# A change to a kernel

A Trainium2 kernel in raw Bass. Each change is traced through the code before it is run; then its result is given, and at the end why.

## The inputs

The reference program's inputs, by name, type and shape:

~~~text
x: float32 [16, 128, 128]
ctx_1024: float32 [16, 128, 128]
mask_BxS2_bf1: bool [16, 128]
L0_xattn_W_Q: float32 [128, 128]
L0_xattn_W_K: float32 [128, 128]
L0_xattn_W_V: float32 [128, 128]
L0_xattn_W_O: float32 [128, 128]
L0_ffn_rhs: float32 [128, 128]
L1_xattn_Wq: float32 [128, 128]
L1_xattn_bq: float32 [128]
L1_xattn_Wk: float32 [128, 128]
L1_xattn_bk: float32 [128]
L1_xattn_Wv: float32 [128, 128]
L1_xattn_bv: float32 [128]
L1_xattn_Wo: float32 [128, 128]
L1_xattn_bo: float32 [128]
L1_ffn_router_w: float32 [128, 8]
L1_ffn_w_gate: float32 [8, 128, 64]
L1_ffn_w_up: float32 [8, 128, 64]
L1_ffn_w_down: float32 [8, 64, 128]
L1_ffn_ws_gate: float32 [128, 128]
L1_ffn_ws_up: float32 [128, 128]
L1_ffn_ws_down: float32 [128, 128]
~~~

## The kernel

This version passes the check below. Parts that the changes do not touch are left out, as marked.

~~~python
from contextlib import ExitStack
import numpy as np
import concourse.bass as bass
from concourse import mybir
F32 = mybir.dt.float32
F32R = mybir.dt.float32r
BF16 = mybir.dt.bfloat16
U8 = mybir.dt.uint8
ALU = mybir.AluOpType
ACT = mybir.ActivationFunctionType
AX = mybir.AxisListType
B, S, D = 16, 128, 128
GB = 4
# ... lines 14 to 17 left out
NE, FE, FS = 8, 64, 128
NC = NE * FE // 128
# ... lines 20 to 25 left out
PACK = [("ident", 128), ("wq0", 128), ("wk0", 128), ("wv01", 256), ("mask0", 4), ("mask1", 4),
        ("bq1", 1), ("bk1", 1), ("bv1", 1), ("wo0", 128), ("rhsT", 128), ("wq1", 128), ("wk1", 128), ("wo1", 128),
        ("bo1", 128), ("maskM", 4), ("tri", 64), ("rowM", GB * 4),
# ... lines 29 to 38 left out
BANK_USES = {
# ... lines 40 to 47 left out
BANK_OF = {use: bank for bank, uses in BANK_USES.items() for use in uses}
def upto(g, use):
    uses = BANK_USES[BANK_OF[use]]
# ... lines 51 to 56 left out
def build(nc, x_d, ctx_d, mask_d, pack_d, out_d):
    with ExitStack() as stack:
# ... lines 59 to 63 left out
        def const(name):
            return pack[:, COL[name][0]:COL[name][1]]
        ident, mask0, mask1, maskM = const("ident"), const("mask0"), const("mask1"), const("maskM")
        down = const("down").rearrange("p (c d) -> p c d", c=NB)
# ... lines 68 to 70 left out
        routerH, routerL = sb("routerH", [128, NE], F32R), sb("routerL", [128, NE], F32R)
# ... lines 72 to 130 left out
        tke, tkp, rank, Wt = (sb(n, [128, GB, NE]) for n in ("tke", "tkp", "rank", "Wt"))
        ge, gt, gmix = (sb(n, [128, GB, NE, NE]) for n in ("ge", "gt", "gmix"))
# ... lines 133 to 136 left out
        bank = {"A0": psA[:, 0:512], "A1": psA[:, 512:1024]}
        for n in ("C0", "C1", "C2", "C3", "D", "O"):
            bank[n] = stack.enter_context(nc.psum_tensor("ps" + n, [128, 512], F32))[:, :]
# ... lines 140 to 149 left out
        ln = [{n: sem(f"ln{i}_{n}") for n in ("stats", "mv", "var", "rstd", "shift", "out")} for i in range(4)]
# ... lines 151 to 161 left out
        tks = {n: sem("tk_" + n) for n in ("max", "exp", "sum", "rec", "p", "gt", "ge", "mix", "max2", "rank", "w")}
# ... lines 163 to 176 left out
        def has_next(g):
            return not (isinstance(g, int) and g == NG - 1)
        @block.sync
        def _(sp):
# ... lines 181 to 208 left out
            def queries_in(g, b):
                if b == 0:
                    sp.wait_ge(q_written, 48 * g + 48)
                if b >= 2:
                    use = f"s{4 * b - 5}"
                    sp.wait_ge(full[BANK_OF[use]], upto(g, use))
# ... lines 215 to 224 left out
            for i, end in enumerate(SPLITS):
                sp.dma_start(pack[:, at:end], pack_d[:, at:end]).then_inc(s_pack[i], 16)
                at = end
# ... lines 228 to 230 left out
            def stage_a(g):
                keys_out(g)
                if has_next(g):
                    load_ctx(g + 1)
                keys_in(g)
                if has_next(g):
# ... lines 237 to 247 left out
                queries_in(m, 3)
                store(m)
            skewed(sp, stage_a, both, stage_c)
            sp.wait_ge(s_out, 16 * NG + 1)
        @block.gpsimd
        def _(pool):
            p = nc.gpsimd
            p.memset(nhalf[:], -0.5).then_inc(zeroed, 1)
            def zeros():
                p.memset(ones[:], 1.0).then_inc(cst["ones"], 1)
                for t in (Kg0, Vm0, VS1, negM1, MX, lgs, Wx, Qg1, QS1):
                    a = t[:]
                    p.memset(a.bitcast(F32) if a.dtype == F32R else a, 0.0).then_inc(zeroed, 1)
                p.memset(y3[:], 0.0).then_inc(s_out, 1)
            def rstd(i, g):
                pool.wait_ge(ln[i]["var"], g + 1)
                p.tensor_tensor(lnrs[i][:], lnve[i][:], nhalf[:], ALU.pow).then_inc(ln[i]["rstd"], 1)
            def masks(g):
                pool.wait_ge(mk["row"], g + 1)
                wait(pool, mk["fill"], g * GB)
                p.tensor_tensor(omk[:], ones[:].unsqueeze(1).to_broadcast([128, GB, 128]), mrow[:], ALU.subtract)
                p.tensor_tensor(mdiag[:], mrow[:], ident.unsqueeze(1).to_broadcast([128, GB, 128]),
                                ALU.mult).then_inc(mk["diag"], 1)
            def headsum(g, b):
                n = GB * g + b
                pool.wait_ge(exp0, n + 1)
                e = E0[b % 2]
                if b >= 2 or not first_group(g):
                    pool.wait_ge(hrec_ready, n - 1)
                p.tensor_tensor(hs[:, 0:4], e[:, 0:4], e[:, 4:8], ALU.add).then_inc(hs_step, 1)
                pool.wait_ge(hs_step, 2 * n + 1)
                p.tensor_tensor(hs[:, 4:6], hs[:, 0:2], hs[:, 2:4], ALU.add).then_inc(hs_step, 1)
                pool.wait_ge(hs_step, 2 * n + 2)
                p.tensor_tensor(hsum[b % 2][:], hs[:, 4], hs[:, 5], ALU.add).then_inc(hsum_ready, 1)
            def bias_residual(g):
                pool.wait_ge(x2_ready, g + 1)
                pool.wait_ge(cst["cb"], 1)
# ... lines 285 to 294 stand in the diff
                zeros()
                pool.wait_ge(s_pack[0], 16)
                pool.wait_ge(s_pack[1], 16)
                pool.wait_ge(s_pack[2], 16)
                pool.wait_ge(zeroed, 10)
                pool.wait_ge(cst["ones"], 1)
                masks(g)
                for b in range(GB):
                    headsum(g, b)
                rstd(1, g)
                rstd(2, g)
                bias_residual(g)
                rstd(0, g + 1)
            def both(g):
                masks(g)
                for b in range(GB):
# ... lines 311 to 324 stand in the diff
            a = nc.scalar
            def wfull(use, g):
                act.wait_ge(full[BANK_OF[use]], upto(g, use))
            def normalize(i, src, g):
                act.wait_ge(ln[i]["shift"], g + 1)
                if i == 0:
                    wait(act, full["A1"], prev(g, "lnT2"))
                elif i == 1:
                    wait(act, q_int, g)
                elif i == 2:
                    act.wait_ge(full["A0"], upto(g, "lnT0"))
                for b in range(GB):
                    ins = a.activation(lnx[i][:, b], src[:, b], ACT.Identity, bias=lnnm[i][:, b:b + 1],
                                       scale=lnrs[i][:, b:b + 1])
                ins.then_inc(ln[i]["out"], 1)
            def prev(g, use):
                return 0 if first_group(g) else upto(g - 1, use)
            def a1_ln(g):
                act.wait_ge(s_x, 16 * g + 16)
                normalize(0, xin, g)
            def a1_t(g):
                wfull("lnT0", g)
                a.copy(lnT0[:], bank["A0"]).then_inc(drained["A0"], 1)
                wfull("ctxT", g)
                a.copy(ctxT[:], bank["A1"]).then_inc(drained["A1"], 1)
            def a1_q(g):
                wfull("Q0", g)
                wait(act, biased0, GB * g)
                for j in range(4):
                    ins = a.activation(Qm0[:, j], bank["A0"], ACT.Copy, scale=mask0[:, j:j + 1])
                ins.then_inc(drained["A0"], 1)
            def a1_v(g):
                wfull("V0", g)
                wait(act, av0, GB * g)
                dst = bass.AP(tensor=Vm0[:].tensor, offset=0, ap=[[GB * H0 * 32, 128], [64, GB * 4], [48, 2], [1, DH0]])
                a.copy(dst, bank["A0"].rearrange("p (n j d) -> p n j d", j=2, d=DH0)).then_inc(drained["A0"], 1)
            def a2_exp(g, b):
                n = GB * g + b
                act.wait_ge(biased0, n + 1)
                if b >= 2 or not first_group(g):
                    act.wait_ge(av0, n - 1)
                a.activation(E0[b % 2][:].rearrange("p h q -> p (h q)"), psA[:, :], ACT.Exp, scale=0.25).then_inc(exp0, 1)
# ... lines 367 to 374 left out
            def a3_k1(g):
                wfull("K1", g)
                wait(act, k_written, 48 * g)
                a.activation(Kh1[:], bank["A1"], ACT.Identity, bias=const("bk1")).then_inc(kh1_ready, 1)
# ... lines 379 to 394 left out
            def a3_q1(g):
# ... lines 396 to 398 left out
                a.activation(Qh1[:], bank["A0"], ACT.Identity, bias=const("bq1")).then_inc(qh1_ready, 1)
            def c1_exp(m, u):
                use = f"s{u}"
                wfull(use, m)
                if u == 8:
                    act.wait_ge(av_even, 2 * m + 1)
                elif u == 12:
                    act.wait_ge(full["C3"], upto(m, "AV01"))
                a.activation(E1[u // 4 % 2][:, u % 4].rearrange("p j q -> p (j q)"), bank[BANK_OF[use]], ACT.Exp,
                             scale=SCALE1).then_inc(drained[BANK_OF[use]], 1)
            def c1_out(m, half):
                use = ("AV01", "AV23")[half]
                wfull(use, m)
                a.copy(OU[:, 2 * half:2 * half + 2].rearrange("p b w q -> p (b w q)"),
                       bank[BANK_OF[use]]).then_inc(drained[BANK_OF[use]], 1)
# ... lines 414 to 421 left out
            def c2_router(m):
                wfull("lg", m)
                a.copy(lgs[0:NE, :], bank["C1"][0:NE, :]).then_inc(drained["C1"], 1)
            def c2_exp(m):
                act.wait_ge(drained["C2"], upto(m, "lgT"))
                a.activation(tke[:], tke[:], ACT.Exp).then_inc(tks["exp"], 1)
            def c2_w(m):
                wfull("WtT", m)
                a.copy(Wx[0:NE, :], bank["D"][0:NE, :]).then_inc(wxh_ready, 1)
            def c2_silu(m, i):
                wfull(f"G{i}", m)
                if i >= 2:
                    last = "U0" if i == 2 else f"W{i - 3}"
                    act.wait_ge(drained[BANK_OF[last]], upto(m, last))
                a.activation(sg[i % 2][:], bank[BANK_OF[f"G{i}"]], ACT.Silu).then_inc(drained[BANK_OF[f"G{i}"]], 1)
            act.wait_ge(s_pack[0], 16)
            a.copy(identr[:], ident).then_inc(cst["act"], 1)
            def late_constants():
                act.wait_ge(s_pack[1], 16)
                act.wait_ge(s_pack[2], 16)
                act.wait_ge(s_pack[3], 16)
                a.copy(routerH[:], const("router"))
                a.copy(guH[:].rearrange("p k c f -> p (k c f)"), raw_gu)
                a.copy(rowM[:], const("rowM"))
                a.copy(selW[:].rearrange("p c k -> p (c k)"), raw_sel).then_inc(cst["whi"], 1)
            def stage_a(g):
                a1_ln(g)
                a1_t(g)
                a1_q(g)
                act.wait_ge(zeroed, 10)
                a1_v(g)
                for b in range(GB):
                    a2_exp(g, b)
                    if b == 0:
                        late_constants()
                a3_ctx(g)
                a3_o0(g)
                a3_k1(g)
                a3_km(g)
                a3_v1(g)
                normalize(1, x1, g)
                normalize(2, x2, g)
                a3_t2(g)
                a3_q1(g)
                a1_ln(g + 1)
            def both(g):
                m = g - 1
# ... lines 469 to 482 stand in the diff
                c2_oT(m)
                a3_k1(g)
                a3_km(g)
                a3_v1(g)
                c2_ln(m)
                normalize(1, x1, g)
                c2_t(m)
                c2_router(m)
                c2_exp(m)
                c2_silu(m, 0)
                c2_silu(m, 1)
                c2_w(m)
                normalize(2, x2, g)
                c2_silu(m, 2)
# ... lines 497 to 505 stand in the diff
                    if u == 11:
                        c1_out(m, 0)
                c1_out(m, 1)
                c2_oT(m)
                c2_ln(m)
                c2_t(m)
                c2_router(m)
                c2_exp(m)
                c2_silu(m, 0)
                c2_silu(m, 1)
                c2_w(m)
                for i in range(2, NB):
                    c2_silu(m, i)
            skewed(act, stage_a, both, stage_c)
        @block.vector
        def _(dve):
            v = nc.vector
            def wfull(use, g):
                dve.wait_ge(full[BANK_OF[use]], upto(g, use))
            def stats(i, src, g):
                for b in range(GB):
                    ins = v.bn_stats(lnst[i][:, b], src[:, b])
                ins.then_inc(ln[i]["stats"], 1)
                dve.wait_ge(ln[i]["stats"], g + 1)
                v.memset(pause[:], 0.0)
                for b in range(GB):
                    ins = v.bn_aggr(lnmv[i][:, b], lnst[i][:, b])
                ins.then_inc(ln[i]["mv"], 1)
                dve.wait_ge(ln[i]["mv"], g + 1)
                v.tensor_scalar(lnve[i][:], lnmv[i][:, :, 1], EPS, None, ALU.add).then_inc(ln[i]["var"], 1)
            def shift(i, g):
                dve.wait_ge(ln[i]["rstd"], g + 1)
                v.scalar_tensor_tensor(out=lnnm[i][:], in0=lnmv[i][:, :, 0], scalar=-1.0, in1=lnrs[i][:],
                                       op0=ALU.mult, op1=ALU.mult).then_inc(ln[i]["shift"], 1)
            def a1_mask(g):
                dve.wait_ge(s_mk, 16 * g + 16)
                wait(dve, mk["diag"], g)
# ... lines 543 to 548 left out
            def a2_max(g, b):
                dve.wait_ge(scored0, GB * g + b + 1)
                v.tensor_reduce(negM0[:], psA[:, :].rearrange("p (h q) -> p q h", h=H0), AX.X, ALU.max,
                                negate=True).then_inc(m0_ready, 1)
            def a2_norm(g, b):
                n = GB * g + b
                dve.wait_ge(hsum_ready, n + 1)
                if b >= 2 or not first_group(g):
                    dve.wait_ge(attn0, n - 1)
                v.reciprocal(hrec[b % 2][:], hsum[b % 2][:]).then_inc(hrec_ready, 1)
                dve.wait_ge(hrec_ready, n + 1)
                e = E0[b % 2]
                v.tensor_tensor(e[:], e[:], hrec[b % 2][:].unsqueeze(1).to_broadcast([128, H0, S]), ALU.mult).then_inc(attn0, 1)
            def a3_fill(g):
# ... lines 563 to 569 left out
                for b in range(GB):
                    v.scalar_tensor_tensor(out=fill[:, b], in0=omk[:, b], scalar=mfill4[:, b:b + 1], in1=mdiag[:, b],
                                           op0=ALU.mult, op1=ALU.add).then_inc(mk["fill"], 1)
            def a3_sums(g):
                if not first_group(g):
                    dve.wait_ge(full["D"], upto(g - 1, "AV23"))
                dst = bass.AP(tensor=VS1[:].tensor, offset=32, ap=[[GB * H1 * 64, 128], [H1 * 64, GB], [256, 4], [65, 4]])
                src = mkeep4[:].unsqueeze(2).unsqueeze(3).to_broadcast([128, GB, 4, 4])
                v.tensor_copy(dst, src).then_inc(ones1_ready, 1)
            def a3_k1(g):
                dve.wait_ge(kh1_ready, g + 1)
                wait(dve, k_written, 48 * g)
                v.scalar_tensor_tensor(out=Kl1[:], in0=bank["A1"], scalar=const("bk1"), in1=Kh1[:].bitcast(F32),
                                       op0=ALU.add, op1=ALU.subtract).then_inc(drained["A1"], 1)
            def a3_x1(g):
                wfull("O0p", g)
                v.tensor_tensor(x1[:], bank3("A0"), xin[:], ALU.add).then_inc(drained["A0"], 1)
# ... lines 587 to 589 left out
            def a3_quant(g):
# ... lines 591 to 593 left out
                v.tensor_scalar(lscale[:], amax[:], 1e-12, INV127, ALU.max, ALU.mult).then_inc(q_scale, 1)
                dve.wait_ge(q_scale, g + 1)
                v.reciprocal(lrec[:], lscale[:]).then_inc(q_rec, 1)
                dve.wait_ge(q_rec, g + 1)
                for b in range(GB):
                    ins = v.tensor_scalar(qz[:, b], lnx[1][:, b], lrec[:, b:b + 1], MAGIC, ALU.mult, ALU.add)
                ins.then_inc(q_int, 1)
            def a3_qT(g):
                wfull("qT", g)
                v.tensor_scalar(qT[:], bank["A1"], -MAGIC, None, ALU.add).then_inc(drained["A1"], 1)
            def a3_x2(g):
                wfull("qmm", g)
                for b in range(GB):
                    ins = v.scalar_tensor_tensor(out=qres[:, b], in0=bank3("A0")[:, b], scalar=lscale[:, b:b + 1],
                                                 in1=rscale[:], op0=ALU.mult, op1=ALU.mult)
                ins.then_inc(drained["A0"], 1)
                dve.wait_ge(drained["A0"], upto(g, "qmm"))
                wait(dve, xb_ready, g)
                v.tensor_tensor(x2[:], x1[:], qres[:], ALU.add).then_inc(x2_ready, 1)
                dve.wait_ge(x2_ready, g + 1)
                stats(2, x2, g)
            def a3_q1(g):
                dve.wait_ge(qh1_ready, g + 1)
                wait(dve, q_written, 48 * g)
                v.scalar_tensor_tensor(out=Ql1[:], in0=bank["A0"], scalar=const("bq1"), in1=Qh1[:].bitcast(F32),
                                       op0=ALU.add, op1=ALU.subtract).then_inc(drained["A0"], 1)
            def b_max(m, u):
                use = f"max{u}"
                wfull(use, m)
                v.tensor_reduce(negM1[:, 4 * u:4 * u + 4], bank[BANK_OF[use]].rearrange("p (j k) -> p j k", j=4), AX.X,
                                ALU.max, negate=True).then_inc(drained[BANK_OF[use]], 1)
            def b_mx(m):
                wfull("MT", m)
                src = bank["D"][0:64, 0:128].unsqueeze(1).to_broadcast([64, 4, 128])
                v.tensor_tensor(MX[0:64], src, maskM[0:64].unsqueeze(2).to_broadcast([64, 4, 128]),
                                ALU.mult).then_inc(drained["D"], 1)
            def c2_rec(m):
                for half in range(2):
                    use = f"TO{half}"
# ... lines 633 to 641 stand in the diff
                                    Rq[:, half].unsqueeze(3).to_broadcast([128, 8, 4, DH1]),
                                    ALU.mult).then_inc(drained[BANK_OF[use]], 1)
            def c2_x3(m):
                wfull("O1p", m)
                dve.wait_ge(xb_ready, m + 1)
                v.tensor_tensor(x3[:], bank3("C3"), xb[:], ALU.add).then_inc(drained["C3"], 1)
                dve.wait_ge(drained["C3"], upto(m, "O1p"))
                stats(3, x3, m)
            def c2_t(m):
                dve.wait_ge(t3h_ready, m + 1)
                v.tensor_tensor(T3l[:], bank["C0"], T3h[:].bitcast(F32), ALU.subtract).then_inc(drained["C0"], 1)
            def c2_soft(m):
                wfull("lgT", m)
                lg = bank3("C2")[:, :, 0:NE]
                v.tensor_reduce(tk["nmax"][:], lg, AX.X, ALU.max, negate=True).then_inc(tks["max"], 1)
                dve.wait_ge(tks["max"], m + 1)
                v.tensor_tensor(tke[:], lg, tk["nmax"][:].unsqueeze(2).to_broadcast([128, GB, NE]), ALU.add)\
                    .then_inc(drained["C2"], 1)
            def c2_topk(m):
                dve.wait_ge(tks["exp"], m + 1)
                v.tensor_reduce(tk["sum"][:], tke[:], AX.X, ALU.add).then_inc(tks["sum"], 1)
                dve.wait_ge(tks["sum"], m + 1)
                v.reciprocal(tk["rec"][:], tk["sum"][:]).then_inc(tks["rec"], 1)
                dve.wait_ge(tks["rec"], m + 1)
                v.tensor_tensor(tkp[:], tke[:], tk["rec"][:].unsqueeze(2).to_broadcast([128, GB, NE]), ALU.mult)\
                    .then_inc(tks["p"], 1)
                dve.wait_ge(tks["p"], m + 1)
                pj = tkp[:].unsqueeze(2).to_broadcast([128, GB, NE, NE])
                pi = tkp[:].unsqueeze(3).to_broadcast([128, GB, NE, NE])
# ... lines 671 to 676 stand in the diff
                v.tensor_reduce(rank[:], gt[:], AX.X, ALU.add).then_inc(tks["rank"], 1)
                dve.wait_ge(tks["rank"], m + 1)
                v.scalar_tensor_tensor(out=Wt[:], in0=rank[:], scalar=TOPK - 0.5, in1=tkp[:], op0=ALU.is_lt,
                                       op1=ALU.mult).then_inc(tks["w"], 1)
            def c2_w(m):
                dve.wait_ge(wxh_ready, m + 1)
                v.tensor_tensor(Wx[32:32 + NE, :], bank["D"][0:NE, :], Wx[0:NE, :].bitcast(F32),
                                ALU.subtract).then_inc(drained["D"], 1)
            def c2_hidden(m, i):
                n = NB * m + i
                bG, bU = BANK_OF[f"G{i}"], BANK_OF[f"U{i}"]
                dve.wait_ge(drained[bG], upto(m, f"G{i}"))
                wfull(f"U{i}", m)
                if i == 0:
                    v.tensor_tensor(hid[0][:], sg[0][:], bank[bU], ALU.mult).then_inc(drained[bU], 1)
                    return
                v.tensor_tensor(sg[i % 2][:], sg[i % 2][:], bank[bU], ALU.mult).then_inc(drained[bU], 1)
                wfull(f"W{i - 1}", m)
                dve.wait_ge(drained[bU], upto(m, f"U{i}"))
                if i >= 2:
                    dve.wait_ge(down_done, n - 1)
                v.tensor_tensor(hid[i % 2][:], sg[i % 2][:], bank["D"], ALU.mult).then_inc(drained["D"], 1)
            def c2_out(m):
                dve.wait_ge(down_done, NB * m + NB)
                dve.wait_ge(s_out, 16 * m + 1)
                v.tensor_tensor(y3[:], bank3("O"), x3[:], ALU.add).then_inc(y_drained, 1)
            def setup():
                dve.wait_ge(s_mask, 16)
                v.tensor_copy(mf[:], m8[:]).then_inc(cst["mf"], 1)
                dve.wait_ge(cst["psT"], 1)
                v.tensor_copy(mcol[:], bank["C0"][:, 0:B]).then_inc(cst["mcol"], 1)
                dve.wait_ge(cst["psN"], 1)
                dve.wait_ge(cst["mcol"], 1)
                v.tensor_scalar(mtmp[:, 0], bank["C1"][:, 0:B], 1.0, None, ALU.max).then_inc(cst["mtmp"], 1)
                v.tensor_scalar(mtmp[:, 2], bank["C1"][:, 0:B], 0.5, None, ALU.is_lt).then_inc(cst["mtmp"], 1)
                dve.wait_ge(cst["mtmp"], 2)
                v.reciprocal(mtmp[:, 1], mtmp[:, 0]).then_inc(cst["mtmp"], 1)
                v.tensor_tensor(mkeep[:], mcol[:], mtmp[:, 2], ALU.add).then_inc(cst["masks"], 1)
                dve.wait_ge(cst["mtmp"], 3)
                v.tensor_tensor(mfill[:], mcol[:], mtmp[:, 1], ALU.mult).then_inc(cst["masks"], 1)
                dve.wait_ge(cst["masks"], 2)
            def setup2():
                dve.wait_ge(s_pack[1], 16)
                v.tensor_reduce(rtmp[:, 0:1], const("rhsT"), AX.X, ALU.max, apply_absolute_value=True).then_inc(cst["rq"], 1)
                dve.wait_ge(cst["rq"], 1)
                v.tensor_scalar(rtmp[:, 1:2], rtmp[:, 0:1], 1e-12, INV127, ALU.max, ALU.mult).then_inc(cst["rq"], 1)
# ... lines 723 to 725 left out
                v.tensor_scalar(rq[:, 0], const("rhsT"), rtmp[:, 2:3], MAGIC, ALU.mult, ALU.add).then_inc(cst["rq"], 1)
                v.tensor_copy(rq[:, 1], rtmp[:, 1:2].to_broadcast([128, 128])).then_inc(cst["rq"], 1)
                v.tensor_copy(y3[:, 0], const("bv1").to_broadcast([128, 128])).then_inc(cst["rq"], 1)
# ... lines 729 to 731 left out
                v.tensor_tensor(cb1[:], bank["C2"][:, 256:384], const("bo1"), ALU.add).then_inc(cst["cb"], 1)
            def setup3():
                dve.wait_ge(s_pack[2], 16)
                dve.wait_ge(cst["whi"], 1)
                v.tensor_tensor(routerL[:], const("router"), routerH[:].bitcast(F32), ALU.subtract)
                dve.wait_ge(s_pack[3], 16)
                v.tensor_tensor(guL[:].rearrange("p k c f -> p (k c f)"), raw_gu,
                                guH[:].rearrange("p k c f -> p (k c f)").bitcast(F32), ALU.subtract).then_inc(cst["wlo"], 1)
            def a1_stats(g):
                dve.wait_ge(s_x, 16 * g + 16)
                stats(0, xin, g)
            def stage_a(g):
                a1_stats(g)
                dve.wait_ge(s_pack[0], 16)
                setup()
                shift(0, g)
                a1_mask(g)
                dve.wait_ge(zeroed, 10)
                a1_k(g)
                a3_fill(g)
                a3_sums(g)
                a2_max(g, 0)
                setup2()
                for b in range(1, GB):
                    a2_max(g, b)
                    a2_norm(g, b - 1)
                a2_norm(g, GB - 1)
                a3_k1(g)
                a3_x1(g)
                a3_stats1(g)
                setup3()
                shift(1, g)
                a3_quant(g)
                a3_qT(g)
                a3_x2(g)
                shift(2, g)
                a3_q1(g)
                a1_stats(g + 1)
                shift(0, g + 1)
# ... lines 771 to 817 stand in the diff
                for u in range(16):
                    b_max(m, u)
                b_mx(m)
                c2_rec(m)
                c2_x3(m)
                shift(3, m)
                c2_t(m)
                c2_soft(m)
                c2_topk(m)
                c2_keep(m)
                c2_hidden(m, 0)
                c2_w(m)
                for i in range(1, NB):
                    c2_hidden(m, i)
                c2_out(m)
            skewed(dve, stage_a, both, stage_c)
        @block.tensor
        def _(pe):
            t = nc.tensor
            def claim(use, g):
                bk = BANK_OF[use]
                if bk in ("A0", "A1") or BANK_USES[bk].index(use) > 0:
                    wait(pe, drained[bk], upto(g, use) - 1)
                return bank[bk]
            def done(ins, use):
                ins.then_inc(full[BANK_OF[use]], 1)
            def wdrained(use, g):
                pe.wait_ge(drained[BANK_OF[use]], upto(g, use))
            def turn(use, src, g):
                ps = claim(use, g)
                for b in range(GB):
                    ins = t.transpose(ps[:, 128 * b:128 * b + 128], src[:, b], ident)
                done(ins, use)
            def project(use, w, xT, g):
                ps = claim(use, g)
                done(t.matmul(ps, w, xT, start=True, stop=True), use)
            def a1(g):
# ... lines 855 to 858 left out
            def a1_p(g):
                wdrained("lnT0", g)
                project("Q0", const("wq0"), lnT0[:], g)
                wdrained("ctxT", g)
                project("K0", const("wk0"), ctxT[:], g)
            def a1_v(g):
                ps = claim("V0", g)
                for b in range(GB):
                    ins = t.matmul(ps[:, 128 * b:128 * b + 128], ctxT[:, 128 * b:128 * b + 128], const("wv01")[:, 0:128],
                                   start=True, stop=True)
                done(ins, "V0")
            def a2_scores(g, b):
                n = GB * g + b
                if b == 0:
                    pe.wait_ge(drained["A0"], upto(g, "V0"))
                    pe.wait_ge(drained["A1"], upto(g, "K0"))
                else:
                    pe.wait_ge(exp0, n)
                cols = slice(128 * b, 128 * b + 128)
                for k in range(2):
                    ins = t.matmul(psA[:, 512 * k:512 * k + 512], Kg0[:, k, cols], Qm0[:, :, cols], start=True, stop=True)
                ins.then_inc(scored0, 1)
            def a2_bias(g, b):
                n = GB * g + b
                pe.wait_ge(m0_ready, n + 1)
                mv = negM0[:].unsqueeze(1).to_broadcast([128, 4, S])
                for k in range(2):
                    ins = t.matmul(psA[:, 512 * k:512 * k + 512], identr[:], mv, start=False, stop=True,
                                   skip_group_check=True)
                ins.then_inc(biased0, 1)
            def a2_av(g, b):
                n = GB * g + b
                pe.wait_ge(attn0, n + 1)
                if b == 0:
                    wait(pe, o0_drained, g)
                cols = slice(128 * b, 128 * b + 128)
                for j in range(2):
                    for p in range(4):
                        ins = t.matmul(bank["O"][32 * p:32 * p + 32, cols], Vm0[:, b, 2 * p + j, :], E0[b % 2][:, 2 * p + j, :],
                                       start=(j == 0), stop=(j == 1), tile_position=(0, 32 * p))
                ins.then_inc(av0, 1)
# ... lines 900 to 906 left out
            def a3_k1(g):
                wdrained("cfT", g)
                project("K1", const("wk1"), cfT[:], g)
            def a3_v1(g):
                ps = claim("V1", g)
                for b in range(GB):
                    ins = t.matmul(ps[:, 128 * b:128 * b + 128], ctxT[:, 128 * b:128 * b + 128],
                                   const("wv01")[:, 128:256], start=True, stop=True)
                done(ins, "V1")
            def a3_o0(g):
                pe.wait_ge(o0_drained, g + 1)
                ps = claim("O0p", g)
                for b in range(GB):
                    ins = t.matmul(ps[:, 128 * b:128 * b + 128], O0T[:, 128 * b:128 * b + 128], const("wo0"),
# ... lines 921 to 934 left out
            def a3_q1(g):
                wdrained("lnT2", g)
                project("Q1", const("wq1"), lnT2[:], g)
            def b_scores(m, u):
                b, G = divmod(u, 4)
                cols = slice(128 * b, 128 * b + 128)
                if u == 0:
                    pe.wait_ge(qg1_dma, 64 * m + 64)
                    pe.wait_ge(km1_ready, 4 * m + 4)
                ps = claim(f"max{u}", m)
                done(t.matmul(ps, Qg1[:, G, cols], Km1[:, :, cols], start=True, stop=True), f"max{u}")
# ... lines 946 to 950 left out
            def c1_scores(m, u):
                b, G = divmod(u, 4)
                cols = slice(128 * b, 128 * b + 128)
                if u == 0:
                    pe.wait_ge(ks1_dma, 16 * m + 16)
                    wdrained("MT", m)
                if G == 0:
                    pe.wait_ge(qs1_dma[b % 2], 128 * m + 64 * (b // 2) + 64)
                ps = claim(f"s{u}", m)
                t.matmul(ps, KS1[:, G, cols], QS1[:, b % 2, G].rearrange("r j q -> r (j q)"), start=True, stop=False)
                done(t.matmul(ps, rowM[:, u:u + 1].to_broadcast([128, 128]), MX[:].rearrange("p j q -> p (j q)"), start=False, stop=True), f"s{u}")
            def c1_av(m, b):
                for u in range(4 * b + 1, 4 * b + 4):
                    wdrained(f"s{u}", m)
                use = ("AV01", "AV23")[b // 2]
                if b == 0:
                    pe.wait_ge(ones1_ready, m + 1)
                    wdrained("V1", m)
                if b % 2 == 0:
                    claim(use, m)
                for w in range(2):
                    cols = slice(256 * (b % 2) + 128 * w, 256 * (b % 2) + 128 * w + 128)
                    for j in range(4):
                        for k in range(2):
                            G = 2 * w + k
                            ins = t.matmul(bank[BANK_OF[use]][64 * k:64 * k + 64, cols], VS1[:, b, 4 * G + j, :],
                                           E1[b % 2][:, G, j, :], start=(j == 0), stop=(j == 3), tile_position=(0, 64 * k))
                if b % 2:
                    done(ins, use)
                else:
                    ins.then_inc(av_even, 1)
            def c2_back(m, half):
                wdrained(("AV01", "AV23")[half], m)
                use = f"TO{half}"
                ps = claim(use, m)
                for n in range(4):
                    ins = t.transpose(ps[:, 128 * n:128 * n + 128], OU[:, 2 * half + n // 2, n % 2], ident)
# ... lines 988 to 992 left out
            def c2_o(m):
                wdrained("OT", m)
                ps = claim("O1p", m)
                for b in range(GB):
                    ins = t.matmul(ps[:, 128 * b:128 * b + 128], O1T[:, 128 * b:128 * b + 128], const("wo1"),
# ... lines 998 to 1006 left out
            def c2_router(m):
                wdrained("T3", m)
                ps = claim("lg", m)
                done(split_product(ps[0:NE, :], routerH[:], routerL[:]), "lg")
# ... lines 1011 to 1016 left out
            def c2_wT(m):
                pe.wait_ge(tks["w"], m + 1)
                ps = claim("WtT", m)
                for b in range(GB):
                    ins = t.transpose(ps[0:NE, 128 * b:128 * b + 128], Wt[:, b], ident)
# ... lines 1022 to 1028 left out
            def c2_w(m, i):
                if i == 1:
                    wdrained("WtT", m)
                ps = claim(f"W{i - 1}", m)
                done(t.matmul(ps, selW[:, i - 1], Wx[:], start=True, stop=True), f"W{i - 1}")
# ... lines 1034 to 1048 left out
                pe.wait_ge(cst["mcol"], 1)
                pe.wait_ge(cst["ones"], 1)
                t.matmul(bank["C1"][:, 0:B], ones[:], mcol[:], start=True, stop=True).then_inc(cst["psN"], 1)
            def setup2():
                pe.wait_ge(cst["rq"], 6)
                t.transpose(bank["C2"][:, 0:128], rq[:, 0], ident)
                t.transpose(bank["C2"][:, 128:256], rq[:, 1], ident)
                t.matmul(bank["C2"][:, 256:384], y3[:, 0], const("wo1"), start=True, stop=True).then_inc(cst["psR"], 1)
            def stage_a(g):
                setup()
                a1(g)
                a1_p(g)
                a1_v(g)
                pe.wait_ge(cst["act"], 1)
                for b in range(GB):
                    a2_scores(g, b)
                    if b == 1:
                        setup2()
                    if b > 1:
                        a2_av(g, b - 2)
                    a2_bias(g, b)
                a2_av(g, GB - 2)
                a3_ctx(g)
                a2_av(g, GB - 1)
                pe.wait_ge(s_pack[1], 16)
                a3_k1(g)
                a3_o0(g)
                a3_v1(g)
                a3_qT(g)
                a3_qmm(g)
                a3_t2(g)
                a3_q1(g)
                pe.wait_ge(cst["wlo"], 1)
            def c2_blocks(m, i):
                c2_w(m, i)
                if i + 1 < NB:
                    c2_gate(m, i + 1)
                    c2_up(m, i + 1)
# ... lines 1087 to 1117 stand in the diff
                c2_back(m, 1)
                a2_av(g, GB - 1)
                a3_k1(g)
                c2_oT(m)
                a3_o0(g)
                c2_o(m)
                a3_v1(g)
                c2_t(m)
                c2_router(m)
                c2_gate(m, 0)
                c2_lgT(m)
                a3_qT(g)
                c2_gate(m, 1)
                c2_up(m, 0)
                a3_qmm(g)
                c2_up(m, 1)
                c2_wT(m)
                c2_down(m, 0)
                c2_blocks(m, 1)
                a3_t2(g)
                c2_blocks(m, 2)
                a3_q1(g)
                c2_blocks(m, 3)
                c2_blocks(m, 4)
            def stage_c(m):
                for u in range(16):
                    b_scores(m, u)
                b_turn(m)
                for b in range(GB):
                    for u in range(4):
                        c1_scores(m, 4 * b + u)
                    if b > 0:
                        c1_av(m, b - 1)
                c2_back(m, 0)
                c1_av(m, GB - 1)
                c2_back(m, 1)
                c2_oT(m)
                c2_o(m)
# ... lines 1156 to 1168 left out
def kernel(x, ctx_1024, mask_BxS2_bf1, L0_xattn_W_Q, L0_xattn_W_K, L0_xattn_W_V, L0_xattn_W_O, L0_ffn_rhs,
# ... lines 1170 to 1175 left out
    def experts_in(w, ws):
        return np.concatenate([arr(w).transpose(1, 0, 2).reshape(D, NE * FE), arr(ws)], axis=1)
# ... lines 1178 to 1181 left out
    e8 = np.arange(NE)
    f = np.float32
    parts = {
# ... lines 1185 to 1193 left out
        "tri": np.broadcast_to((e8[None, :] < e8[:, None]).astype(f).reshape(1, NE * NE), (128, NE * NE)),
# ... lines 1195 to 1213 left out
~~~

## The check

Each version is built for the chip and then run in the instruction-level simulator with its race detector on. The run must end, and the outputs must be finite and agree with the reference within bounds. A version can fail by a data race, a semaphore race, a deadlock, NaN or inf, wrong values, a read of memory that it has not written, or a refusal by the build. The simulator fills memory that was never written with NaN and refuses most reads of bytes that still belong to an earlier tile.

## Change 1, to the kernel above

~~~diff
--- before.py
+++ after.py
@@ -285,10 +285,6 @@
                 if not first_group(g):
                     pool.wait_ge(drained["C3"], upto(g - 1, "O1p"))
                 p.tensor_tensor(xb[:], x2[:], cb1[:].unsqueeze(1).to_broadcast([128, GB, D]), ALU.add).then_inc(xb_ready, 1)
-            def mix(m):
-                pool.wait_ge(tks["ge"], m + 1)
-                tri = const("tri").rearrange("p (i j) -> p i j", i=NE).unsqueeze(1).to_broadcast([128, GB, NE, NE])
-                p.tensor_tensor(gmix[:], ge[:], tri, ALU.mult).then_inc(tks["mix"], 1)
             def stage_a(g):
                 pool.wait_ge(zeroed, 1)
                 rstd(0, g)
@@ -311,14 +307,12 @@
                     headsum(g, b)
                 rstd(3, g - 1)
                 rstd(1, g)
-                mix(g - 1)
+                if has_next(g):
+                    rstd(0, g + 1)
                 rstd(2, g)
                 bias_residual(g)
-                if has_next(g):
-                    rstd(0, g + 1)
             def stage_c(m):
                 rstd(3, m)
-                mix(m)
             skewed(pool, stage_a, both, stage_c)
         @block.scalar
         def _(act):
@@ -469,14 +463,18 @@
                 a1_t(g)
                 a1_q(g)
                 a1_v(g)
-                for b in range(GB):
-                    c1_exp(m, 4 * b)
-                    c1_exp(m, 4 * b + 1)
-                    a2_exp(g, b)
-                    c1_exp(m, 4 * b + 2)
-                    c1_exp(m, 4 * b + 3)
-                    if b == 2:
-                        c1_out(m, 0)
+                def exps(begin, end):
+                    for u in range(begin, end):
+                        c1_exp(m, u)
+                a2_exp(g, 0)
+                a2_exp(g, 1)
+                exps(0, 5)
+                a2_exp(g, 2)
+                exps(5, 10)
+                a2_exp(g, 3)
+                exps(10, 13)
+                c1_out(m, 0)
+                exps(13, 16)
                 c1_out(m, 1)
                 a3_ctx(g)
                 a3_o0(g)
@@ -497,9 +495,9 @@
                 a3_t2(g)
                 c2_silu(m, 3)
                 a3_q1(g)
-                c2_silu(m, 4)
                 if has_next(g):
                     a1_ln(g + 1)
+                c2_silu(m, 4)
             def stage_c(m):
                 for u in range(16):
                     c1_exp(m, u)
@@ -633,9 +631,6 @@
                     wfull(use, m)
                     ps = bank[BANK_OF[use]].rearrange("p (n c) -> p n c", n=8)
                     v.reciprocal(Rq[:, half], ps[:, :, 32:36]).then_inc(rec1, 1)
-                for half in range(2):
-                    use = f"TO{half}"
-                    ps = bank[BANK_OF[use]].rearrange("p (n c) -> p n c", n=8)
                     dve.wait_ge(rec1, 2 * m + half + 1)
                     out = Oq[:, 2 * half:2 * half + 2].rearrange("p b (n j d) -> p (b n) j d", j=4, d=DH1)
                     v.tensor_tensor(out, ps[:, :, 0:32].rearrange("p n (j d) -> p n j d", j=4),
@@ -671,6 +666,9 @@
                 v.tensor_tensor(gt[:], pj, pi, ALU.is_gt)
                 v.tensor_tensor(ge[:], pj, pi, ALU.is_ge).then_inc(tks["ge"], 1)
             def c2_keep(m):
+                dve.wait_ge(tks["ge"], m + 1)
+                tri = const("tri").rearrange("p (i j) -> p i j", i=NE).unsqueeze(1).to_broadcast([128, GB, NE, NE])
+                v.tensor_tensor(gmix[:], ge[:], tri, ALU.mult).then_inc(tks["mix"], 1)
                 dve.wait_ge(tks["mix"], m + 1)
                 v.tensor_tensor(gt[:], gt[:], gmix[:], ALU.max).then_inc(tks["max2"], 1)
                 dve.wait_ge(tks["max2"], m + 1)
@@ -771,47 +769,49 @@
             def both(g):
                 m = g - 1
                 a1_mask(g)
-                for u in range(4):
-                    b_max(m, u)
+                def maxima(begin, end):
+                    for u in range(begin, end):
+                        b_max(m, u)
+                maxima(0, 4)
                 a1_k(g)
-                for u in range(4, 12):
-                    b_max(m, u)
+                maxima(4, 10)
                 a2_max(g, 0)
-                for u in range(12, 16):
-                    b_max(m, u)
+                maxima(10, 16)
+                a2_max(g, 1)
                 b_mx(m)
+                a2_norm(g, 0)
+                a2_max(g, 2)
                 a3_fill(g)
-                a2_norm(g, 0)
-                for b in range(1, GB):
-                    a2_max(g, b)
-                    if b > 1:
-                        a2_norm(g, b - 1)
+                a2_norm(g, 1)
+                a2_max(g, 3)
+                a2_norm(g, 2)
                 a2_norm(g, GB - 1)
                 c2_rec(m)
+                c2_x3(m)
+                a3_x1(g)
                 a3_k1(g)
-                a3_x1(g)
-                c2_x3(m)
+                shift(3, m)
                 a3_stats1(g)
-                shift(3, m)
-                shift(1, g)
                 a3_sums(g)
                 c2_t(m)
+                shift(1, g)
+                if has_next(g):
+                    a1_stats(g + 1)
                 a3_quant(g)
                 c2_soft(m)
                 a3_qT(g)
                 c2_topk(m)
+                c2_keep(m)
                 a3_x2(g)
-                c2_keep(m)
                 c2_hidden(m, 0)
+                c2_w(m)
                 shift(2, g)
-                c2_w(m)
+                if has_next(g):
+                    shift(0, g + 1)
                 c2_hidden(m, 1)
                 c2_hidden(m, 2)
                 c2_hidden(m, 3)
                 a3_q1(g)
-                if has_next(g):
-                    a1_stats(g + 1)
-                    shift(0, g + 1)
                 c2_hidden(m, 4)
                 c2_out(m)
             def stage_c(m):
@@ -1087,31 +1087,42 @@
                 c2_down(m, i)
             def both(g):
                 m = g - 1
+                def maxima(begin, end):
+                    for u in range(begin, end):
+                        b_scores(m, u)
+                def scores(begin, end):
+                    for u in range(begin, end):
+                        c1_scores(m, u)
                 a1(g)
-                for u in range(4):
-                    b_scores(m, u)
+                maxima(0, 4)
                 a1_p(g)
-                for u in range(4, 8):
-                    b_scores(m, u)
+                maxima(4, 8)
                 a1_v(g)
-                for u in range(8, 12):
-                    b_scores(m, u)
+                maxima(8, 10)
                 a2_scores(g, 0)
-                for u in range(12, 16):
-                    b_scores(m, u)
+                maxima(10, 14)
+                a2_bias(g, 0)
+                maxima(14, 16)
+                a2_scores(g, 1)
                 b_turn(m)
-                for b in range(GB):
-                    if b > 0:
-                        a2_scores(g, b)
-                    c1_scores(m, 4 * b)
-                    c1_scores(m, 4 * b + 1)
-                    a2_bias(g, b)
-                    c1_scores(m, 4 * b + 2)
-                    if b > 0:
-                        a2_av(g, b - 1)
-                    c1_scores(m, 4 * b + 3)
-                    if b > 0:
-                        c1_av(m, b - 1)
+                a2_bias(g, 1)
+                scores(0, 2)
+                a2_scores(g, 2)
+                scores(2, 4)
+                a2_av(g, 0)
+                scores(4, 5)
+                a2_bias(g, 2)
+                scores(5, 8)
+                c1_av(m, 0)
+                a2_scores(g, 3)
+                a2_av(g, 1)
+                scores(8, 10)
+                a2_bias(g, 3)
+                scores(10, 12)
+                c1_av(m, 1)
+                a2_av(g, 2)
+                scores(12, 16)
+                c1_av(m, 2)
                 c2_back(m, 0)
                 c1_av(m, GB - 1)
                 a3_ctx(g)
~~~

### Trace

1. Hunks in order.
   - Pool: `mix` is deleted, with its wait on `tks["ge"]`. In `both`, `rstd(0, g + 1)` moves before `rstd(2, g)`. `stage_c` loses `mix`.
   - ACT `both`: `a2_exp` and `c1_exp` are re-interleaved, touching psA, E0, E1, the s-banks and C3. `a1_ln(g + 1)` moves before `c2_silu(m, 4)`.
   - DVE `c2_rec`: its two loops are merged (Rq, `rec1`, TO0/TO1). `c2_keep` now computes `gmix` on DVE.
   - DVE `both`: maxima, `a2_max`/`a2_norm`, `c2_x3`, `shift(3)`, `shift(1)`, `c2_t`, `a1_stats(g + 1)`, `c2_keep` and `shift(0, g + 1)` are reordered.
   - PE `both`: `b_scores`, `c1_scores`, `a2_*` and `c1_av` are reordered.

2. `gmix` on DVE. Does it read `ge` before it is complete? `dve.wait_ge(tks["ge"], m + 1)` follows the increment in `c2_topk`, and `dve.wait_ge(tks["mix"], m + 1)` precedes the max. The operands are SBUF, with broadcast inputs like those Pool used. `tri` is in `pack`, and DVE waits on `s_pack[1]`, `[2]` and `[3]` in its first stage. `gt` is written by the instruction just before `ge`, and both complete on one strict FIFO before the later waits are met. This closes.

3. `c2_rec` merged, m=0: half 0 gives `rec1`=1 and waits for 1. Half 1 waits for TO1, gives 2 and waits for 2. The wait `2 * m + half + 1` matches, each half is read from its own bank, and the TO0 drain only comes earlier. PE `c2_back(m, 1)` may already be queued, so nothing depends on a late drain.

4. Attention head, both(1), g=1, m=0, n=4..7. PE issues `a2_scores(1,0)`, which waits for drains of V0 and K0. Those are met by ACT `a1_v` and by DVE `a1_k` after `maxima(0, 4)`. DVE runs `maxima(4, 10)` and then `a2_max(1,0)` (scored0 ≥ 5). PE has issued b_scores up to 9 and then a2_scores 0, so that wait is met. PE `maxima(10, 14)` needs drains of earlier maxima only, then `a2_bias(1,0)` needs `m0_ready` ≥ 5. ACT `a2_exp(1,0)` makes exp0=5 and PE `a2_scores(1,1)` passes. DVE drains 10..15 and takes `a2_max(1,1)`, giving `m0_ready`=6. PE `b_turn` sits between a2_scores 1 and a2_bias 1, and `b_mx` follows `a2_max` 1. No cycle here.

5. Middle trip. PE issues s0, s1, then `a2_scores(1,2)` needs exp0 ≥ 6. ACT issues `a2_exp(1,1)` before any `c1_exp`, and that needs biased0 ≥ 6 from a2_bias 1, already issued. s2 and s3 follow, then `a2_av(1,0)` with attn0 ≥ 5 from `a2_norm(1,0)`, placed after `b_mx`. s4 is issued before a2_bias 2. ACT drains s0..s4 and then takes `a2_exp(1,2)`, which needs biased0 ≥ 7 and av0 ≥ 5, both issued earlier on PE.

6. Last trip. ACT `exps(5, 10)` includes u=8, waiting `av_even` ≥ 1. PE issues s5..s7 and `c1_av(0,0)` before s8, so the wait is met by work that needs only s1..s3 drained. `a2_scores(1,3)` needs exp0 ≥ 7. `a2_av(1,1)` needs attn0 ≥ 6 from `a2_norm(1,1)`. s8, s9 and a2_bias 3 (`m0_ready` ≥ 8, DVE `a2_max(1,3)`) follow. u=12 waits for AV01, from `c1_av(0,1)` after s11. ACT has drained s10 and s11 by then. This part makes progress. The reuse of `negM0` is held because scored0 for b follows a2_bias for b−1 on PE.

7. DVE tail, new order: `c2_rec`, `c2_x3`, `a3_x1`, `a3_k1`, `shift(3, m)`, `a3_stats1`, `a3_sums`, `c2_t(m)`, `shift(1, g)`. Can `c2_x3` stall on O1p? PE issues a3_k1, c2_oT, a3_o0 and c2_o in that order, ahead of `a3_v1`. None of these needs `a3_x1` or DVE's `a3_k1`, so `c2_x3` proceeds. ACT `a3_k1` is then met by K1, and `kh1_ready` reaches DVE.

8. `shift(3, 0)` waits for Pool `rstd(3, 0)`, first on Pool after the headsums; it is met. ACT `c2_ln(0)` then runs the fourth normalize.

9. Is DVE `c2_t(0)` reachable before `shift(1, 1)`? Its first line is `dve.wait_ge(t3h_ready, m + 1)`, so `t3h_ready` must reach 1. T3h is taken from bank C0 after PE's transposes. The Pool block prints no such write and cannot touch PSUM, and DVE only reads T3h. The producer is therefore ACT's `c2_t(m)`, whose body lies in left-out lines, but whose place in `both` is printed.

10. ACT's order in `both(1)` is printed: `c2_ln(m)`, `normalize(1, x1, g)`, `c2_t(m)`. `normalize` opens with `act.wait_ge(ln[i]["shift"], g + 1)`, here `ln[1]["shift"]` ≥ 2. The only increment is DVE's `shift(1, g)`. Stage_a(0) gave 1, and the second comes from `shift(1, 1)`, now queued behind DVE `c2_t(0)`.
    - DVE waits for `t3h_ready` ≥ 1.
    - ACT, which would supply it, waits for `ln[1]["shift"]` ≥ 2.
    - DVE supplies that only after the first wait.

   Before the change, `shift(1, g)` stood directly after `shift(3, m)` and ahead of `c2_t(m)`, which kept this open.

11. Could another path break the cycle? ACT issues in program order (strict FIFO in the Trainium skill's "TensorE: Matmul & The Clock Gate"), so `c2_t(0)` cannot pass the blocked activation. DVE's queue is in order too. Stage_a has no `c2_t`, so the first group gets through and the stop comes at both(1).

12. Remaining places. `a1_stats(g + 1)` moved earlier depends on SP's x load, whose position is left out, so no claim follows. Pool's rstd order 1, 0, 2 matches DVE's stats order. ACT `a1_ln(g + 1)` still waits for lnT2, which PE issues earlier.

13. Forecast: the two-engine wait cycle between DVE `c2_t(0)` and ACT `normalize(1, x1, 1)` is met on every schedule. No race or wrong value has surfaced ahead of it, so the run should stop in a deadlock.

Verdict before the run: it deadlocks (chance of passing: 4 in 100).

### Result

The version deadlocked.

~~~text
DeadlockException: Deadlock detected!
simulate(): machine quiescent with 9 timeline(s) still parked — deadlock:
  Core 0: ACT waits for DVE, DVE waits for ACT.
  The program has branches, so an instruction said to be still to come may never run.
  Core 0: ACT is stuck at I-700 (EventSemaphore, just before kernel.py:331): ln1_shift (Sem153) is 1 and must be >= 2. DVE I-1368 (TensorScalarPtr, kernel.py:536) would add 1, but comes 1 instruction after I-1366, where DVE is stuck; 1 more instruction would add to it.
  Core 0: DVE is stuck at I-1366 (TensorTensor, kernel.py:647): t3h_ready (Sem196) is 0 and must be >= 1. ACT I-708 (TensorCopy, kernel.py:415) would add 1, but comes 6 instructions after I-700, where ACT is stuck; 2 more instructions would add to it.
  Core 0: PE is stuck at I-2472 (EventSemaphore, just before kernel.py:1004): drained_C0 (Sem109) is 11 and must be >= 12. ACT I-563 (Activation, kernel.py:401) adds 1 on each pass of its loop, and ACT is stuck in that loop at I-700; 44 more instructions would add to it.
  Core 0: SP is stuck at I-154 (DMACopy, kernel.py:204): qh1_ready (Sem186) is 1 and must be >= 2. ACT I-760 (Activation, kernel.py:393) would add 1, but comes 34 instructions after I-700, where ACT is stuck; 1 more instruction would add
~~~

## Trying a fix

Step 10 found this cycle. The message confirms it: ACT lacks `ln1_shift` 2, due from DVE `shift(1, g)`, and DVE lacks `t3h_ready` 1, due from ACT's `c2_t`. The repair must put `shift(1, g)` before DVE's `c2_t(m)`, keeping the rest of the new order.

~~~diff
--- before.py
+++ after.py
@@ -794,6 +794,6 @@
                 a3_stats1(g)
                 a3_sums(g)
+                shift(1, g)
                 c2_t(m)
-                shift(1, g)
                 if has_next(g):
                     a1_stats(g + 1)
~~~

DVE's `shift(1, g)` needs only Pool `rstd(1, g)`, fed by the statistics ahead of it, so ACT can leave `normalize(1, x1, g)` and supply T3h. No count changes. The remaining risk is the earlier `a1_stats(g + 1)`: if SP's left-out load of x comes after its wait for `qh1_ready`, a second deadlock appears. The printed start of SP's `stage_a` makes an earlier load likely, so a pass is expected. Chance of passing: 84 in 100.

The patched version passed the check.

The pass confirms that `shift(1, g)` ahead of `c2_t(m)` ends the stop; the patched version was not run on a chip. The patch cures the fault. It gives up only this one swap. Moving ACT's `c2_t(m)` ahead of `normalize(1, x1, g)` would be another place, untested. The forecast's earlier load of x rested on left-out SP lines. The pass shows no deadlock there, and no other hunk was tested alone.

## Why change 1 failed

The deciding rule is in the code: of two in-order queues, each waited for an increment that stood behind the other's wait. The Trainium skill's "TensorE: Matmul & The Clock Gate" gives ACT and DVE strict FIFO, and "Debugging Trainium Hangs" lists unsatisfiable waits as a cause of hangs. A chip would hang as well; not run.

The trace in hindsight. Step 10 decided it. Step 9 inferred ACT as the producer of `t3h_ready` although the body of ACT's `c2_t` is left out, and the message confirms it with I-708.

Step 6 is false where it says that `c1_av(0,0)` is "work that needs only s1..s3 drained". The code also has `pe.wait_ge(ones1_ready, m + 1)`, that is 1, and `wdrained("V1", m)`. Stage_a(0) supplies both, so the step's conclusion stands.

Step 4's claim on bank drains and step 7's on `c2_oT` and `a3_o0` rested partly on left-out lines. The patched version differs from the failing one only in the swap and passed, so the check found no further fault in the other reorderings taken together, including the `a1_stats(g + 1)` that step 12 left open.

To carry over. When work is reordered on one in-order engine, pair each moved wait with its producer's place in the other engine's queue. Check that the producer does not sit behind a wait fed, directly or through further engines, by an increment that now follows the moved wait.
